# A change to a kernel

A Trainium2 kernel in raw Bass. Each change is traced through the code before it is run; then its result is given, and at the end why.

## The inputs

From the reference program:

~~~python
kernel_name = 'mk_adaln_d1_jaxref_r4_c55e5d'
_drawn_inputs = setup_inputs
def setup_inputs(seed: int=0):
    np.random.seed(seed)
    _w = jnp.asarray
    def _L0_attn_setup():
        import jax, jax.numpy as jnp
        import numpy as np
        B, T = (4, 512)
        D_MODEL = 256
        N_HEADS = 8
        HEAD_DIM = 64
        KV_LRANK = 64
        def _orthogonalize_per_head(w):
            chunks = w.reshape(N_HEADS, HEAD_DIM, D_MODEL)
            def ns(m):
                A = m @ m.T
                Bm = 1.5 * jnp.eye(HEAD_DIM, dtype=m.dtype) - 0.5 * A
                return Bm @ m
            return jax.vmap(ns)(chunks).reshape(w.shape)
        key = jax.random.key(seed)
        ks = jax.random.split(key, 6)
        def lin(k, out_dim, in_dim):
            bound = 1.0 / np.sqrt(in_dim)
            return jax.random.uniform(k, (out_dim, in_dim), jnp.float32, -bound, bound)
        Wq = _orthogonalize_per_head(lin(ks[0], N_HEADS * HEAD_DIM, D_MODEL))
        return {'x': jax.random.normal(ks[1], (B, T, D_MODEL), jnp.float32), 'Wq': Wq, 'Wkv_down': lin(ks[2], KV_LRANK, D_MODEL), 'Wk_up': lin(ks[3], N_HEADS * HEAD_DIM, KV_LRANK), 'Wv_up': lin(ks[4], N_HEADS * HEAD_DIM, KV_LRANK), 'Wo': lin(ks[5], D_MODEL, N_HEADS * HEAD_DIM)}
    _L0_attn_in = _L0_attn_setup()
    def _L0_ffn_setup():
        import jax, jax.numpy as jnp
        import numpy as np
        R = 64
        key = jax.random.key(seed)
        k1, k2, k3 = jax.random.split(key, 3)
        B, S, D_IN, D_OUT = (8, 1024, 256, 256)
        x = jax.random.normal(k1, (B, S, D_IN), dtype=jnp.float32)
        weight = jax.random.normal(k2, (D_OUT, D_IN), dtype=jnp.float32) * (1.0 / np.sqrt(D_IN))
        disha = jax.random.normal(k3, (R, D_OUT), dtype=jnp.float32) * 0.01
        return {'x': x, 'weight': weight, 'disha': disha}
    _L0_ffn_in = _L0_ffn_setup()
    _L0_c = _w((lambda *s: np.random.randn(*s).astype(np.float32) * 0.05)(16, 256))
    _L0_wmod = _w((lambda *s: np.random.randn(*s).astype(np.float32) * 0.05)(256, 6 * 256) * 256 ** (-0.5))
    _d = {'L0_attn_x': _L0_attn_in['x'], 'L0_attn_Wq': _L0_attn_in['Wq'], 'L0_attn_Wkv_down': _L0_attn_in['Wkv_down'], 'L0_attn_Wk_up': _L0_attn_in['Wk_up'], 'L0_attn_Wv_up': _L0_attn_in['Wv_up'], 'L0_attn_Wo': _L0_attn_in['Wo'], 'L0_ffn_weight': _L0_ffn_in['weight'], 'L0_ffn_disha': _L0_ffn_in['disha'], 'L0_c': _L0_c, 'L0_wmod': _L0_wmod}
    _x0 = _d['L0_attn_x']
    _d['L0_attn_x'] = jax.random.normal(jax.random.fold_in(jax.random.key(seed), 1), (16, 1024, 256), dtype=_x0.dtype)
    del _x0
    return _d
def setup_inputs(seed=0):
    import zlib
    import numpy as np
    out = dict(_drawn_inputs(seed))
    spreads = {}
    factors = {'L0_attn_Wq': 8.0,
     'L0_attn_Wkv_down': 8.0,
     'L0_attn_Wk_up': 8.0,
     'L0_attn_Wv_up': 8.0,
     'L0_attn_Wo': 8.0,
     'L0_ffn_weight': 5.997,
     'L0_ffn_disha': 37.496}
    for name, (base, spread) in spreads.items():
        noise = np.random.default_rng([zlib.crc32(name.encode()), seed]).standard_normal(out[name].shape)
        drawn = base * np.exp(spread * noise) if base else spread * noise
        out[name] = jnp.asarray(drawn.astype(out[name].dtype))
    for name, factor in factors.items():
        out[name] = (out[name] * factor).astype(out[name].dtype)
    return out
~~~

## The kernel

This version passes the check below. Parts that the changes do not touch are left out, as marked.

~~~python
from contextlib import ExitStack
from functools import lru_cache
import concourse.bass as bass
from concourse import mybir
P = 128
ALU = mybir.AluOpType
ACT = mybir.ActivationFunctionType
AX_X = mybir.AxisListType.X
F32 = mybir.dt.float32
F32R = mybir.dt.float32r
B, T, D = 16, 1024, 256
H, HD, R = 8, 64, 64
PAIRS = H // 2
HALF = T // 2
NT = T // P
NF = D // P
STEPS = H * NT
SCALE = float(HD) ** -0.5
EPS = 1e-5
GATE_FLOOR = 0.25
CHUNKS = 4
CT = NT // CHUNKS
RING = 4
ADDS = NT - 1
QUARTERS = 4
QR, QC = P // QUARTERS, T // QUARTERS
GROUPS = STEPS // NT
SPREAD_LAG, RECIP_LAG, OUT_LAG, BACK_LAG, MIX_LAG = 1, 2, 2, 3, 5
MIXED = 2
MAX_LAG = 48
AHEAD_LOAD, AHEAD_STATS, AHEAD_APPLY = 44, (48, 49, 50, 51), 53
NEXT_LOAD, NEXT_STATS, NEXT_APPLY = 61, (0, 1, 2, 3), 4
HALVES = (tuple(range(NT // 2, NT)), tuple(range(NT // 2)))
OUT_GATES_LOAD, OUT_GATE, OUT_HI, OUT_LO = 44, 52, 54, (56, 59)
FFN_GATE, FFN_HI, FFN_LO = (1, 8), (3, 9), (3, 11)
PLAN = {
    "query": (40, 42, 50, 58, STEPS, STEPS + 2, STEPS + 4, STEPS + 6),
    "norm_t": (8, 10, 16, 18),
    "latent": (26, 32),
    "values_t": (54, 60),
    "mixed_hi": (9, 16, 24, 40),
    "mixed_lo": (10, 17, 25, 41),
    "out_proj": (12, 14, 20, 22, 30, 36, 44, 46),
    "norm2": (16, 25, 38, 49),
    "norm2_t": (24, 34, 48, 56),
    "h2_split": (25, 35, 49, 57),
    "ffn": (28, 38, 52, 62),
}
def step_of(kind, i):
    if kind in PLAN:
        return PLAN[kind][i]
    return {
        "max_row": STEPS - NT + 1 + NT * i,
        "denominator": NT * (i + 1) + 3,
    }[kind]
LAST = {
    "mixed_hi": (1, 2, 5, 6),
    "mixed_lo": (1, 2, 5, 6),
    "out_proj": (2, 3, 4, 4, 8, 8, 10, 10),
    "norm2": (4, 5, 9, 11),
    "norm2_t": (7, 9, 12, 13),
    "h2_split": (7, 9, 12, 13),
    "ffn": (9, 11, 14, 15),
}
FIRST = {
    "norm_t": (1, 2, 3, 4),
    "latent": (6, 8),
    "query": (10, 12, 50, 58) + PLAN["query"][4:],
    "wo_t": (49, 51),
    "gate": (52,),
    "wo_fold": (53, 55, 56, 59),
    "values_t": (54, 60),
    "weight_t": (61, 62),
}
FOLDS = {"wo_t": (2, 1), "gate": (1, 1), "wo_fold": (4, 1), "weight_t": (2, 1)}
PIECES = {"norm_t": (2 * NF, 1), "latent": (2, 1), "values_t": (2, 1), "query": (2 * PAIRS, 1), "max_row": (GROUPS, 1),
          "denominator": (GROUPS, 0), "out_proj": (NT, -1), "norm2_t": (CHUNKS, -1), "ffn": (CHUNKS, -1)}
class Slot:
    def __init__(self, c, par, has_nn=True, has_n=True, has_c=True, has_o=True):
        self.c, self.n, self.o = c, c + 1, c - 1
        self.par = par
        self.has_nn, self.has_n, self.has_c, self.has_o = has_nn, has_n, has_c, has_o
        self.pieces = self._pieces()
    def _batch(self, which):
        return {1: (self.n, self.has_n), 0: (self.c, self.has_c), -1: (self.o, self.has_o)}[which]
    def step(self, kind, i):
        if kind in LAST and not self.has_c:
            return LAST[kind][i]
        if kind in FIRST and self.c < 0:
            return FIRST[kind][i]
        return step_of(kind, i)
    def _pieces(self):
        found = []
        for rank, (kind, (count, which)) in enumerate([*PIECES.items(), *(FOLDS.items() if self.c < 0 else ())]):
            for i in range(count):
                s = self.step(kind, i)
                w = which
                if s >= STEPS:
                    s, w = s - STEPS, which - 1
                batch, there = self._batch(w)
                if there:
                    found.append((s, rank, kind, i, w))
        return sorted(found)
    def at(self, s):
        return [(kind, i, self._batch(w)[0], w) for (t, _, kind, i, w) in self.pieces if t == s]
    def rooms(self):
        return FIRST_ROOMS if self.c < 0 else (0,) if self.has_c else LAST_ROOMS
    def place(self, kind, i):
        at = [(k, j) for (_, _, k, j, _) in self.pieces].index((kind, i))
        rooms = self.rooms()
        room = rooms[at % len(rooms)]
        return room, self.used(room) + at // len(rooms)
    def used(self, room):
        count = 0
        for c in range(-1, self.c):
            z = flagged(c)
            if room in z.rooms():
                count += len(range(z.rooms().index(room), len(z.pieces), len(z.rooms())))
        return count
    def max_item(self, s):
        if s >= MAX_LAG:
            return (self.n, s - MAX_LAG) if self.has_n else None
        return (self.c, STEPS - MAX_LAG + s) if self.has_c else None
@lru_cache(None)
def flagged(c):
    return Slot(c, c % 2, has_nn=c + 2 < B, has_n=c + 1 < B, has_c=0 <= c < B, has_o=c > 0)
FIRST_ROOMS = (0, 1, 2, 3)
LAST_ROOMS = (0, 4, 5, 6, 7, 2, 3)
ROOMS = 8
def first(z):
    return z.n == 0
def run_slots(eng, body):
    for c in range(-1, B + 1):
        body(flagged(c))
def need(eng, sem, count):
    if count > 0:
        eng.wait_ge(sem, count)
def need_alone(eng, sem, count):
    need(eng, sem, count)
    eng.nop(nofuse=True)
def adaln_block(nc, x, wq, wkv_down, wk_up, wv_up, wo, weight, disha, c, wmod, out):
    gates_dram = nc.dram_tensor("gates_scratch", [B, 2 * D], F32, kind="Internal").ap()
    recip_dram = nc.dram_tensor("recip_scratch", [2, T], F32, kind="Internal").ap()
    with ExitStack() as ctx:
        def sb(name, shape, dt=F32):
            return ctx.enter_context(nc.sbuf_tensor(name, shape, dt))
        def psum(name, shape):
            return ctx.enter_context(nc.psum_tensor(name, shape, F32))
        def sem(name):
            return ctx.enter_context(nc.semaphore(name))
        ps_scores = psum("ps_score", [P, T])
        ps_max = [psum(f"ps_max{i}", [P, T]) for i in range(2)]
        ps_mix = psum("ps_mix", [P, HALF])
        ps_side = psum("ps_side", [P, HALF])
        ps_score = [ps_scores[:, i * HALF:(i + 1) * HALF] for i in range(2)]
# ... lines 156 to 182 left out
        query = sb("query", [P, H, T], F32R)
        query_m = sb("query_m", [P, 2, T], F32R)
        neg_max = sb("neg_max", [P, STEPS])
        max_row = [sb(f"max_row{i}", [NT, P], F32R) for i in range(2)]
        probs = sb("probs", [P, RING, T])
        prob_sum = [sb(f"prob_sum{i}", [P, T]) for i in range(2)]
        recip = sb("recip", [P, HALF])
        denoms = sb("denoms", [P, HALF // R])
        denoms_r = sb("denoms_r", [P, HALF // R])
        prob_total = recip
        mixed = [sb(f"mixed{i}", [P, PAIRS, T]) for i in range(2)]
        mixed_hi = sb("mixed_hi", [P, PAIRS, CT * P], F32R)
        mixed_lo = sb("mixed_lo", [P, PAIRS, CT * P], F32R)
        x_mid = [sb(f"x_mid{i}", [P, CT, D]) for i in range(CHUNKS)]
        stats2 = [sb(f"stats2_{i}", [P, CT, 6]) for i in range(2)]
        moments2 = [sb(f"moments2_{i}", [P, CT, 2]) for i in range(2)]
        rstd2 = [sb(f"rstd2_{i}", [P, 3, CT]) for i in range(2)]
        x_norm2 = sb("x_norm2", [P, CT, D])
        gates = sb("gates", [P, 2, D])
        h2_t = sb("h2_t", [P, NF, CT * P])
        h2_hi = sb("h2_hi", [P, NF, CT * P], F32R)
        h2_lo = sb("h2_lo", [P, NF, CT * P], F32R)
        w_ffn_gated = x_norm2[:, :, :]
        stage = [m[:, :, :].rearrange("p a t -> p (a t)") for m in mixed]
        s_wmod = stage[0][:, 0:3072].rearrange("p (k n) -> p k n", k=NF)
        s_wo = stage[0][:, 3072:4096].rearrange("p (k n) -> p k n", k=NF)
        s_wq = stage[1][:, 0:1024].rearrange("p (k n) -> p k n", k=PAIRS)
# ... lines 210 to 222 left out
        def full(eng, z, kind, i, wait=need):
            room, count = z.place(kind, i)
            wait(eng, side_full[room], count + 1)
        def drained(eng, z, kind, i, wait=need):
            room, count = z.place(kind, i)
            wait(eng, side_drained[room], count + 1)
        def last_full(eng, z):
            for room in flagged(z.c - 1).rooms():
                need(eng, side_full[room], z.used(room))
        def last_drained(eng, z):
            for room in flagged(z.c - 1).rooms():
                need(eng, side_drained[room], z.used(room))
        def mixed_parts(z, i):
            if not z.has_c and i % 2:
                return [query_m[:, j, :].rearrange("p (k n) -> p k n", k=PAIRS) for j in range(2)]
            return mixed_hi[:, :, :], mixed_lo[:, :, :]
        def h2_parts(z, g):
            if not z.has_c and g % 2:
                return [t[:, :, 0:CT * P] for t in (h_whole, h_hi, h_lo)]
            return h2_t[:, :, :], h2_hi[:, :, :], h2_lo[:, :, :]
        def group_queries(g):
            p, half = divmod(g, 2)
            return query[:, 2 * p:2 * p + 2, half * HALF:(half + 1) * HALF]
        def normed2(z, g):
            if not z.has_c and g % 2:
                return values[0][:, :, :].rearrange("p k n -> p (k n)").rearrange("p (j d) -> p j d", j=CT)
            return x_norm2[:, :, :]
# ... lines 250 to 263 left out
        x_mid_loaded = [sem(f"x_mid_loaded{i}") for i in range(CHUNKS)]
# ... lines 265 to 274 left out
        side_drained = [sem(f"side_drained{r}") for r in range(ROOMS)]
# ... lines 276 to 282 left out
        mixed_split = sem("mixed_split")
        w_ffn_hi_done = sem("w_ffn_hi_done")
        w_ffn_split = sem("w_ffn_split")
        h2_hi_done = sem("h2_hi_done")
        h2_split = sem("h2_split")
        query_hi_done = sem("query_hi_done")
        key_hi_done = sem("key_hi_done")
        adds_done = sem("adds_done")
# ... lines 291 to 304 left out
        stats2_steps = sem("stats2_steps")
        rstd2_steps = sem("rstd2_steps")
        x_normed2 = sem("x_normed2")
# ... lines 308 to 395 left out
        def _(pe):
# ... lines 397 to 419 left out
            def project(side, rows, cols):
                products = [(w, h, f) for f in range(NF) for w, h in ((w_in_hi, h_hi), (w_in_hi, h_lo), (w_in_lo, h_hi))]
                for j, (w, h, f) in enumerate(products):
                    last = nc.tensor.matmul(side[:, :], w[:, f, rows], h[:, f, cols],
                                            start=(j == 0), stop=(j == len(products) - 1))
                return last
            def mix(z, s):
# ... lines 427 to 431 left out
                        need(pe, side_drained[1], z.used(1))
                for j in range(2):
                    last = nc.tensor.matmul(ps_mix[j * R:j * R + R, :], values[par][:, k, :],
                                     probs[:, s % RING, j * HALF:(j + 1) * HALF],
                                     start=(k == 0), stop=(k == NT - 1))
                if k == NT - 1:
                    last.then_inc(group_done, 1)
            def scores(z, s):
                g, k = divmod(s, NT)
# ... lines 441 to 477 left out
            def side_work(z, s):
                for kind, i, b, w in z.at(s):
# ... lines 480 to 521 left out
                    elif kind == "out_proj":
                        if i == 0:
                            need(pe, w_out_split, len(OUT_LO) * (b + 1))
                        g, j = divmod(i, CT)
                        need(pe, mixed_split, CHUNKS * b + g + 1)
                        need(pe, side_drained[room], count)
                        m_hi, m_lo = mixed_parts(z, g)
                        products = [(mp, wp, p) for p in range(PAIRS)
                                    for mp, wp in ((m_hi, w_out_hi), (m_lo, w_out_hi), (m_hi, w_out_lo))]
                        for q, (mp, wp, p) in enumerate(products):
                            last = nc.tensor.matmul(side[:, 0:D], mp[:, p, j * P:(j + 1) * P],
                                                    wp[:, p, :], start=(q == 0), stop=(q == len(products) - 1))
                    elif kind == "norm2_t":
                        need(pe, x_normed2, NT * b + CT * (i + 1))
                        need(pe, side_drained[room], count)
# ... lines 537 to 592 left out
            def slot(z):
                for s in range(STEPS):
                    scores(z, s)
                    maximum(z, s)
                    mixes(z, s)
                    side_work(z, s)
            run_slots(pe, slot)
        @block.scalar
        def _(act):
            act.wait_ge(c_loaded, 32)
            nc.scalar.activation(s_silu[:, 0, :, :], s_c, ACT.Exp, scale=-1.0).then_inc(exp_c_made, 1)
            def split_h2(z, g):
                drained(act, z, "norm2_t", g)
                old = g - 1 if z.has_c else g - 2
                if old >= 0:
                    full(act, z, "ffn", old)
                else:
                    last_full(act, z)
                whole, hi, lo = h2_parts(z, g)
                nc.scalar.activation(hi, whole, ACT.Copy).then_inc(h2_hi_done, 1)
            act.wait_ge(fold_a_kept, 6)
            nc.scalar.activation(w_in_hi[:, :, :], s_w_in, ACT.Copy).then_inc(w_hi_done, 1)
            def slot(z):
                for s in range(STEPS):
                    if z.has_c:
                        old = s - RING
                        go, ko = divmod(old, NT)
                        need(act, adds_done, ADDS * (GROUPS * z.c + go) + max(ko, 1))
                        for half in range(2):
                            need(act, scores_ready, 2 * (STEPS * z.c + s) + half + 1)
                            nc.scalar.activation(probs[:, s % RING, half * HALF:(half + 1) * HALF], ps_score[half],
                                                 ACT.Exp, scale=SCALE).then_inc(exps_done, 1)
                    if s % NT == 2 and (z.has_o if s < NT else z.has_c):
                        g, zg = (s // NT - 1, z) if s >= NT else (GROUPS - 1, flagged(z.o))
                        p, half = divmod(g, 2)
                        need(act, group_done, GROUPS * zg.c + g + 1)
                        nc.scalar.activation(mixed[zg.par][:, p, half * HALF:(half + 1) * HALF], ps_mix[:, :],
                                             ACT.Copy).then_inc(group_evacuated, 1)
                    if s == FFN_HI[z.has_c] and z.has_o:
                        need(act, ffn_gated, z.o + 1)
                        nc.scalar.activation(w_ffn_hi[:, :, :], w_ffn_gated, ACT.Copy).then_inc(w_ffn_hi_done, 1)
                    if s == OUT_HI and z.has_c:
                        need(act, out_gated, z.c + 1)
                        nc.scalar.activation(w_out_hi[:, :, :], w_out_gated[:, :, :], ACT.Copy).then_inc(w_out_hi_done, 1)
                    for g in range(CHUNKS):
                        if z.has_o and z.has_c and s == z.step("h2_split", g):
                            split_h2(z, g)
                    for g in range(CHUNKS):
                        if z.has_o and s == z.step("mixed_hi", g):
# ... lines 642 to 644 left out
                                need(act, group_mixed, GROUPS * (z.o + 1))
                            old = g - 1 if z.has_c else g - 2
                            if old >= 0:
                                for j in range(CT):
                                    full(act, z, "out_proj", CT * old + j)
                            else:
                                last_full(act, z)
                            nc.scalar.activation(mixed_parts(z, g)[0], mixed[1 - z.par][:, :, g * CT * P:(g + 1) * CT * P],
                                                 ACT.Copy).then_inc(mixed_hi_done, 1)
                    for kind, i, b, w in z.at(s):
                        room, count = z.place(kind, i)
                        side = rooms[room]
                        if kind == "query":
# ... lines 658 to 716 left out
        def _(pool):
# ... lines 718 to 724 left out
            def inverse_root(moments, rstd, steps, count):
                nc.gpsimd.tensor_scalar(rstd[:, 0, :], moments[:, :, 1], EPS, None, ALU.add).then_inc(steps, 1)
                nc.gpsimd.tensor_scalar(rstd[:, 2, :], moments[:, :, 0], -1.0, None, ALU.mult).then_inc(steps, 1)
                need(pool, steps, count + 2)
                n = rstd.shape[2]
                nc.gpsimd.tensor_tensor(out=rstd[:, 1, :], in0=rstd[:, 0, :], in1=minus_half[:, 0:n], op=ALU.pow).then_inc(steps, 1)
                need_alone(pool, steps, count + 3)
            def apply(n, part):
                tiles = HALVES[part]
                cols = slice(tiles[0], tiles[-1] + 1)
                need_alone(pool, stats1_steps, 2 * NT * n + NT * (part + 1))
                inverse_root(moments1[:, cols, :], rstd1[:, :, cols], rstd1_steps, 3 * (2 * n + part))
                for t in tiles:
                    nc.gpsimd.tensor_scalar(x_in[:, t, :], x_in[:, t, :], rstd1[:, 2, t:t + 1], rstd1[:, 1, t:t + 1],
                                            ALU.add, ALU.mult).then_inc(x_normed, 1)
# ... lines 740 to 754 left out
            def add_probs(z, s):
                g, k = divmod(s, NT)
                if k == 0:
                    return
                done = ADDS * (GROUPS * z.c + g) + k - 1
                total = prob_sum[g % 2]
                need(pool, exps_done, 2 * (STEPS * z.c + s + 1))
                if k > 1:
                    need(pool, adds_done, done)
                before = probs[:, (s - 1) % RING, :] if k == 1 else total[:, :]
                nc.gpsimd.tensor_tensor(out=total[:, :], in0=before, in1=probs[:, s % RING, :], op=ALU.add).then_inc(adds_done, 1)
            def slot(z):
                for s in range(STEPS):
                    if s == 0 and z.has_o:
                        add_probs(Slot(z.o, 1 - z.par), STEPS - 1)
                    if s > 0 and z.has_c:
                        add_probs(z, s - 1)
                    if s == NEXT_APPLY:
                        if z.has_o:
                            last_drained(pool, z)
                            nc.gpsimd.tensor_copy(mod2[:, :], mod_cols[:, z.o:z.o + 1, 4:8].rearrange("p b k -> p (b k)")).then_inc(mod2_set, 1)
                    if s == NEXT_APPLY and z.has_n:
                        if first(z):
                            apply(0, 0)
                        apply(z.n, 1)
                        last_drained(pool, z)
                        if first(z):
                            pool.wait_ge(mod_kept, 4)
                        nc.gpsimd.tensor_copy(mod1[:, :], mod_cols[:, z.n:z.n + 1, 0:4].rearrange("p b k -> p (b k)")).then_inc(mod1_set, 1)
                    if s == STEPS - 1 and first(z):
                        make_gates(z)
                    if s == (STEPS - 1 if first(z) else AHEAD_APPLY) and z.has_nn:
                        apply(z.n + 1, 0)
                    if s == FFN_GATE[z.has_c] and z.has_o:
                        need(pool, gates_loaded, 16 * (z.o + 1))
                        last_full(pool, z)
                        if z.o == 0:
                            for k in range(NF):
                                drained(pool, flagged(-1), "weight_t", k)
                        nc.gpsimd.tensor_tensor(out=w_ffn_gated[:, :, :], in0=w_ffn[:, :, :],
                                                in1=gates[:, 1:2, :].broadcast_to([P, NF, D]), op=ALU.mult).then_inc(ffn_gated, 1)
                    if s == OUT_GATE and z.has_c:
                        need(pool, gates_loaded, 16 * (z.c + 1))
                        if z.has_o:
                            full(pool, z, "out_proj", NT - 1)
                        else:
                            for i in range(4):
                                drained(pool, flagged(-1), "wo_fold", i)
                        nc.gpsimd.tensor_tensor(out=w_out_gated[:, :, :], in0=w_out[:, :, :],
                                                in1=gates[:, 0:1, :].broadcast_to([P, PAIRS, D]), op=ALU.mult).then_inc(out_gated, 1)
                    for g in range(CHUNKS):
                        if z.has_o and s == z.step("norm2", g):
                            old = g - 1 if z.has_c else g - 2
                            if old >= 0:
                                full(pool, z, "norm2_t", old, need_alone)
                            need_alone(pool, stats2_steps, 2 * (NT * z.o + CT * (g + 1)))
                            inverse_root(moments2[g % 2], rstd2[g % 2], rstd2_steps, 3 * (CHUNKS * z.o + g))
                            for j in range(CT):
                                nc.gpsimd.tensor_scalar(normed2(z, g)[:, j, :], x_mid[g][:, j, :], rstd2[g % 2][:, 2, j:j + 1],
                                                        rstd2[g % 2][:, 1, j:j + 1], ALU.add, ALU.mult).then_inc(x_normed2, 1)
            run_slots(pool, slot)
        @block.vector
        def _(dve):
            def statistics(n, part, i):
                t = HALVES[part][i]
                if i == 0:
                    need(dve, x_loaded[part], 16 * (n + 1))
                nc.vector.bn_stats(stats1[:, t, :], x_in[:, t, :]).then_inc(stats1_steps, 1)
                need_alone(dve, stats1_steps, 2 * (NT * n + NT // 2 * part + i) + 1)
                nc.vector.bn_aggr(moments1[:, t, :], stats1[:, t, :]).then_inc(stats1_steps, 1)
# ... lines 825 to 849 left out
            def divide(z, s):
                for kind, i, b, w in z.at(s - RECIP_LAG):
                    if kind == "denominator" and z.has_c:
                        need(dve, denoms_spread, 16 * QUARTERS * (GROUPS * b + i + 1))
                        need(dve, recips_out, 16 * (GROUPS * b + i))
                        nc.vector.reciprocal(denoms_r[:, :], denoms[:, :]).then_inc(recips_done, 1)
                zb = z if s >= MIX_LAG else flagged(z.c - 1)
                for kind, i, b, w in zb.at((s - MIX_LAG) % STEPS):
                    if kind == "denominator" and zb.has_c:
                        need(dve, recips_back, 32 * (GROUPS * b + i + 1))
                        need(dve, group_evacuated, GROUPS * b + i + 1)
                        mpar = zb.par if w == 0 else 1 - zb.par
                        p, half = divmod(i, 2)
                        raw = mixed[mpar][:, p, half * HALF:(half + 1) * HALF]
                        nc.vector.tensor_tensor(raw, raw, recip[:, :], ALU.mult).then_inc(group_mixed, 1)
            def divide_last(z, s):
                for kind, i, b, w in z.at(s):
                    if kind == "denominator" and not z.has_c:
                        room, count = z.place(kind, i)
                        need(dve, side_full[room], count + 1)
                        for q in range(CT):
                            cols = slice(q * QC, (q + 1) * QC)
                            done = recips_done if q < CT - 1 else side_drained[room]
                            nc.vector.reciprocal(recip[:, cols], rooms[room][:, cols]).then_inc(done, 1)
                        need(dve, group_evacuated, GROUPS * (b + 1))
                        for q in range(CT):
                            raw = mixed[1 - z.par][:, PAIRS - 1, HALF + q * QC:HALF + (q + 1) * QC]
                            if q < CT - 1:
                                need_alone(dve, recips_done, GROUPS * b + i + 1 + q)
                            else:
                                need_alone(dve, side_drained[room], count + 1)
                            nc.vector.tensor_tensor(raw, raw, recip[:, q * QC:(q + 1) * QC], ALU.mult).then_inc(group_mixed, 1)
            dve.wait_ge(w_hi_done, 1)
            nc.vector.tensor_tensor(w_in_lo[:, :, :], s_w_in, w_in_hi[:, :, :].bitcast(F32), ALU.subtract).then_inc(w_split, 1)
            def slot(z):
                for s in range(STEPS):
# ... lines 886 to 892 left out
                    if s == FFN_LO[z.has_c] and z.has_o:
                        need(dve, w_ffn_hi_done, z.o + 1)
                        nc.vector.tensor_tensor(w_ffn_lo[:, :, :], w_ffn_gated, w_ffn_hi[:, :, :].bitcast(F32),
                                                ALU.subtract).then_inc(w_ffn_split, 1)
                    if s in OUT_LO and z.has_c:
                        need(dve, w_out_hi_done, z.c + 1)
# ... lines 899 to 901 left out
                    for g in range(CHUNKS):
                        if z.has_o and s == z.step("mixed_lo", g):
                            need(dve, mixed_hi_done, CHUNKS * z.o + g + 1)
                            hi, lo = mixed_parts(z, g)
                            nc.vector.tensor_tensor(lo, mixed[1 - z.par][:, :, g * CT * P:(g + 1) * CT * P],
                                                    hi.bitcast(F32), ALU.subtract).then_inc(mixed_split, 1)
                    for kind, i, b, w in z.at(s - 1):
                        if kind == "norm_t":
# ... lines 910 to 912 left out
                            cols = slice(half * HALF, (half + 1) * HALF)
                            nc.vector.tensor_tensor(h_lo[:, f, cols], h_whole[:, i % 2, :], h_hi[:, f, cols].bitcast(F32),
                                                    ALU.subtract).then_inc(h_split, 1)
                    if z.has_n and not first(z) and s in NEXT_STATS:
                        statistics(z.n, 1, NEXT_STATS.index(s))
                    for i, t in enumerate(AHEAD_STATS):
                        if z.has_nn and s == (STEPS - 1 if first(z) else t):
                            statistics(z.n + 1, 0, i)
                    for g in range(CHUNKS):
                        if z.has_o and s == z.step("h2_split", g):
                            need(dve, h2_hi_done, CHUNKS * z.o + g + 1)
                            whole, hi, lo = h2_parts(z, g)
                            nc.vector.tensor_tensor(lo, whole, hi.bitcast(F32), ALU.subtract).then_inc(h2_split, 1)
                    for kind, i, b, w in z.at(s):
                        room, count = z.place(kind, i)
# ... lines 928 to 936 left out
                        elif kind == "latent":
                            need(dve, key_hi_done, 4 * b + 2 * (i + 1))
                            cols = slice(i * HALF, (i + 1) * HALF)
                            nc.vector.tensor_tensor(key_lo[1 - z.par][:, cols], side,
                                                    key_hi[1 - z.par][:, cols].bitcast(F32), ALU.subtract).then_inc(side_drained[room], 1)
                        elif kind == "weight_t":
                            need(dve, side_full[room], count + 1)
                            nc.vector.tensor_tensor(w_ffn[:, i, :], side[:, 0:D], s_disha, ALU.add).then_inc(side_drained[room], 1)
                        elif kind == "out_proj":
                            g, j = divmod(i, CT)
                            need(dve, side_full[room], count + 1)
                            need(dve, x_mid_loaded[g], 16 * (b + 1))
                            nc.vector.tensor_tensor(x_mid[g][:, j, :], side[:, 0:D], x_mid[g][:, j, :], ALU.add).then_inc(side_drained[room], 1)
                            need(dve, side_drained[room], count + 1)
                            if g >= 2:
                                need(dve, rstd2_steps, 3 * (CHUNKS * b + g - 1))
                            nc.vector.bn_stats(stats2[g % 2][:, j, :], x_mid[g][:, j, :]).then_inc(stats2_steps, 1)
                            need_alone(dve, stats2_steps, 2 * (NT * b + i) + 1)
                            nc.vector.bn_aggr(moments2[g % 2][:, j, :], stats2[g % 2][:, j, :]).then_inc(stats2_steps, 1)
                        elif kind == "ffn":
                            need(dve, side_full[room], count + 1)
                            nc.vector.tensor_tensor(x_mid[i][:, :, :], side.rearrange("p (j d) -> p j d", j=CT),
                                                    x_mid[i][:, :, :], ALU.add).then_inc(side_drained[room], 1)
            run_slots(dve, slot)
_INS = ['L0_attn_x', 'L0_attn_Wq', 'L0_attn_Wkv_down', 'L0_attn_Wk_up', 'L0_attn_Wv_up', 'L0_attn_Wo',
        'L0_ffn_weight', 'L0_ffn_disha', 'L0_c', 'L0_wmod']
_OUTS = [((B, T, D), 'float32')]
def kernel(**inputs):
# ... lines 965 to 970 left out
    for name in _INS:
        a = _np.ascontiguousarray(inputs[name])
        arrays[f"in_{name}_dram"] = a
        args.append(nc.dram_tensor(f"in_{name}_dram", a.shape, _mybir.dt.from_np(a.dtype), kind="ExternalInput").ap())
    for i, (shape, dtype) in enumerate(_OUTS):
        dt = _mybir.dt.from_np(_np.dtype(dtype))
        args.append(nc.dram_tensor(f"out_{i}_dram", shape, dt, kind="ExternalOutput").ap())
# ... lines 978 to 982 left out
~~~

## The check

Each version is built for the chip and then run in the instruction-level simulator with its race detector on. The run must end, and the outputs must be finite and agree with the reference within bounds. A version can fail by a data race, a semaphore race, a deadlock, NaN or inf, wrong values, a read of memory that it has not written, or a refusal by the build. The simulator fills memory that was never written with NaN and refuses most reads of bytes that still belong to an earlier tile.

## Change 1, to the kernel above

~~~diff
--- before.py
+++ after.py
@@ -20,43 +20,43 @@
 GATE_FLOOR = 0.25
 CHUNKS = 4
 CT = NT // CHUNKS
-RING = 4
+RING = 6
 ADDS = NT - 1
 QUARTERS = 4
 QR, QC = P // QUARTERS, T // QUARTERS
 GROUPS = STEPS // NT
-SPREAD_LAG, RECIP_LAG, OUT_LAG, BACK_LAG, MIX_LAG = 1, 2, 2, 3, 5
-MIXED = 2
+SPREAD_LAG, RECIP_LAG, OUT_LAG, BACK_LAG, MIX_LAG = 1, 2, 2, 3, 4
+MIXED = 4
 MAX_LAG = 48
-AHEAD_LOAD, AHEAD_STATS, AHEAD_APPLY = 44, (48, 49, 50, 51), 53
-NEXT_LOAD, NEXT_STATS, NEXT_APPLY = 61, (0, 1, 2, 3), 4
+AHEAD_LOAD, AHEAD_STATS, AHEAD_APPLY = 22, (29, 33, 37, 41), 43
+NEXT_LOAD, NEXT_STATS, NEXT_APPLY = 47, (1, 1, 1, 1), 2
 HALVES = (tuple(range(NT // 2, NT)), tuple(range(NT // 2)))
-OUT_GATES_LOAD, OUT_GATE, OUT_HI, OUT_LO = 44, 52, 54, (56, 59)
-FFN_GATE, FFN_HI, FFN_LO = (1, 8), (3, 9), (3, 11)
+OUT_GATES_LOAD, OUT_GATE, OUT_HI, OUT_LO = 8, 27, 45, (45, 49)
+FFN_GATE, FFN_HI, FFN_LO = (1, 3), (3, 5), (3, 5)
 PLAN = {
-    "query": (40, 42, 50, 58, STEPS, STEPS + 2, STEPS + 4, STEPS + 6),
-    "norm_t": (8, 10, 16, 18),
-    "latent": (26, 32),
-    "values_t": (54, 60),
-    "mixed_hi": (9, 16, 24, 40),
-    "mixed_lo": (10, 17, 25, 41),
-    "out_proj": (12, 14, 20, 22, 30, 36, 44, 46),
-    "norm2": (16, 25, 38, 49),
-    "norm2_t": (24, 34, 48, 56),
-    "h2_split": (25, 35, 49, 57),
-    "ffn": (28, 38, 52, 62),
+    "query": (32, 36, 40, 44, 48, 52, STEPS, STEPS + 4),
+    "norm_t": (8, 12, 16, 20),
+    "latent": (24, 28),
+    "values_t": (42, 46),
+    "mixed_hi": (6, 11, 15, 23),
+    "mixed_lo": (9, 13, 17, 25),
+    "out_proj": (10, 14, 22, 30),
+    "norm2": (11, 19, 35, 51),
+    "norm2_t": (18, 34, 50, 56),
+    "h2_split": (21, 37, 53, 57),
+    "ffn": (26, 38, 54, 62),
 }
 def step_of(kind, i):
     if kind in PLAN:
         return PLAN[kind][i]
     return {
-        "max_row": STEPS - NT + 1 + NT * i,
-        "denominator": NT * (i + 1) + 3,
+        "max_row": STEPS - NT + 5 + NT * i,
+        "denominator": NT * (i + 1) + 1,
     }[kind]
 LAST = {
     "mixed_hi": (1, 2, 5, 6),
     "mixed_lo": (1, 2, 5, 6),
-    "out_proj": (2, 3, 4, 4, 8, 8, 10, 10),
+    "out_proj": (2, 4, 8, 10),
     "norm2": (4, 5, 9, 11),
     "norm2_t": (7, 9, 12, 13),
     "h2_split": (7, 9, 12, 13),
@@ -65,7 +65,7 @@
 FIRST = {
     "norm_t": (1, 2, 3, 4),
     "latent": (6, 8),
-    "query": (10, 12, 50, 58) + PLAN["query"][4:],
+    "query": (10, 12, 50, 52, 57, 58) + PLAN["query"][6:],
     "wo_t": (49, 51),
     "gate": (52,),
     "wo_fold": (53, 55, 56, 59),
@@ -74,7 +74,7 @@
 }
 FOLDS = {"wo_t": (2, 1), "gate": (1, 1), "wo_fold": (4, 1), "weight_t": (2, 1)}
 PIECES = {"norm_t": (2 * NF, 1), "latent": (2, 1), "values_t": (2, 1), "query": (2 * PAIRS, 1), "max_row": (GROUPS, 1),
-          "denominator": (GROUPS, 0), "out_proj": (NT, -1), "norm2_t": (CHUNKS, -1), "ffn": (CHUNKS, -1)}
+          "denominator": (GROUPS, 0), "out_proj": (CHUNKS, -1), "norm2_t": (CHUNKS, -1), "ffn": (CHUNKS, -1)}
 class Slot:
     def __init__(self, c, par, has_nn=True, has_n=True, has_c=True, has_o=True):
         self.c, self.n, self.o = c, c + 1, c - 1
@@ -190,7 +190,7 @@
         denoms = sb("denoms", [P, HALF // R])
         denoms_r = sb("denoms_r", [P, HALF // R])
         prob_total = recip
-        mixed = [sb(f"mixed{i}", [P, PAIRS, T]) for i in range(2)]
+        mixed = sb("mixed", [P, 2 * PAIRS + 3, HALF])
         mixed_hi = sb("mixed_hi", [P, PAIRS, CT * P], F32R)
         mixed_lo = sb("mixed_lo", [P, PAIRS, CT * P], F32R)
         x_mid = [sb(f"x_mid{i}", [P, CT, D]) for i in range(CHUNKS)]
@@ -203,7 +203,7 @@
         h2_hi = sb("h2_hi", [P, NF, CT * P], F32R)
         h2_lo = sb("h2_lo", [P, NF, CT * P], F32R)
         w_ffn_gated = x_norm2[:, :, :]
-        stage = [m[:, :, :].rearrange("p a t -> p (a t)") for m in mixed]
+        stage = [probs[:, 2:, :].rearrange("p a t -> p (a t)"), mixed[:, :, :].rearrange("p a t -> p (a t)")]
         s_wmod = stage[0][:, 0:3072].rearrange("p (k n) -> p k n", k=NF)
         s_wo = stage[0][:, 3072:4096].rearrange("p (k n) -> p k n", k=NF)
         s_wq = stage[1][:, 0:1024].rearrange("p (k n) -> p k n", k=PAIRS)
@@ -240,6 +240,13 @@
             if not z.has_c and g % 2:
                 return [t[:, :, 0:CT * P] for t in (h_whole, h_hi, h_lo)]
             return h2_t[:, :, :], h2_hi[:, :, :], h2_lo[:, :, :]
+        def mixed_block(par, p, half):
+            base, count = (0, PAIRS + 1) if half == 0 else (PAIRS + 1, PAIRS + 2)
+            return mixed[:, base + (count - 1 - p if par else p), :]
+        def mixed_chunk(par, g):
+            base, count = (0, PAIRS + 1) if g < CHUNKS // 2 else (PAIRS + 1, PAIRS + 2)
+            at = base + (count - PAIRS if par else 0)
+            return mixed[:, at:at + PAIRS, (g % 2) * CT * P:(g % 2 + 1) * CT * P]
         def group_queries(g):
             p, half = divmod(g, 2)
             return query[:, 2 * p:2 * p + 2, half * HALF:(half + 1) * HALF]
@@ -432,7 +439,7 @@
                         need(pe, side_drained[1], z.used(1))
                 for j in range(2):
                     last = nc.tensor.matmul(ps_mix[j * R:j * R + R, :], values[par][:, k, :],
-                                     probs[:, s % RING, j * HALF:(j + 1) * HALF],
+                                     probs[:, (STEPS * z.c + s) % RING, j * HALF:(j + 1) * HALF],
                                      start=(k == 0), stop=(k == NT - 1))
                 if k == NT - 1:
                     last.then_inc(group_done, 1)
@@ -522,15 +529,16 @@
                     elif kind == "out_proj":
                         if i == 0:
                             need(pe, w_out_split, len(OUT_LO) * (b + 1))
-                        g, j = divmod(i, CT)
-                        need(pe, mixed_split, CHUNKS * b + g + 1)
-                        need(pe, side_drained[room], count)
-                        m_hi, m_lo = mixed_parts(z, g)
+                        need(pe, mixed_split, CHUNKS * b + i + 1)
+                        need(pe, side_drained[room], count)
+                        m_hi, m_lo = mixed_parts(z, i)
                         products = [(mp, wp, p) for p in range(PAIRS)
                                     for mp, wp in ((m_hi, w_out_hi), (m_lo, w_out_hi), (m_hi, w_out_lo))]
-                        for q, (mp, wp, p) in enumerate(products):
-                            last = nc.tensor.matmul(side[:, 0:D], mp[:, p, j * P:(j + 1) * P],
-                                                    wp[:, p, :], start=(q == 0), stop=(q == len(products) - 1))
+                        for j in range(CT):
+                            for q, (mp, wp, p) in enumerate(products):
+                                pair = PAIRS - 1 - p if (1 - z.par) else p
+                                last = nc.tensor.matmul(side[:, j * D:(j + 1) * D], mp[:, p, j * P:(j + 1) * P],
+                                                        wp[:, pair, :], start=(q == 0), stop=(q == len(products) - 1))
                     elif kind == "norm2_t":
                         need(pe, x_normed2, NT * b + CT * (i + 1))
                         need(pe, side_drained[room], count)
@@ -620,19 +628,23 @@
                         need(act, adds_done, ADDS * (GROUPS * z.c + go) + max(ko, 1))
                         for half in range(2):
                             need(act, scores_ready, 2 * (STEPS * z.c + s) + half + 1)
-                            nc.scalar.activation(probs[:, s % RING, half * HALF:(half + 1) * HALF], ps_score[half],
+                            nc.scalar.activation(probs[:, (STEPS * z.c + s) % RING, half * HALF:(half + 1) * HALF], ps_score[half],
                                                  ACT.Exp, scale=SCALE).then_inc(exps_done, 1)
                     if s % NT == 2 and (z.has_o if s < NT else z.has_c):
                         g, zg = (s // NT - 1, z) if s >= NT else (GROUPS - 1, flagged(z.o))
                         p, half = divmod(g, 2)
                         need(act, group_done, GROUPS * zg.c + g + 1)
-                        nc.scalar.activation(mixed[zg.par][:, p, half * HALF:(half + 1) * HALF], ps_mix[:, :],
+                        if zg.has_o and p > half:
+                            need(act, mixed_split, CHUNKS * zg.o + 2 * (half + 1))
+                        nc.scalar.activation(mixed_block(zg.par, p, half), ps_mix[:, :],
                                              ACT.Copy).then_inc(group_evacuated, 1)
                     if s == FFN_HI[z.has_c] and z.has_o:
                         need(act, ffn_gated, z.o + 1)
                         nc.scalar.activation(w_ffn_hi[:, :, :], w_ffn_gated, ACT.Copy).then_inc(w_ffn_hi_done, 1)
                     if s == OUT_HI and z.has_c:
                         need(act, out_gated, z.c + 1)
+                        if z.has_o:
+                            full(act, z, "out_proj", CHUNKS - 1)
                         nc.scalar.activation(w_out_hi[:, :, :], w_out_gated[:, :, :], ACT.Copy).then_inc(w_out_hi_done, 1)
                     for g in range(CHUNKS):
                         if z.has_o and z.has_c and s == z.step("h2_split", g):
@@ -645,13 +657,13 @@
                                 need(act, group_mixed, GROUPS * (z.o + 1))
                             old = g - 1 if z.has_c else g - 2
                             if old >= 0:
-                                for j in range(CT):
-                                    full(act, z, "out_proj", CT * old + j)
+                                full(act, z, "out_proj", old)
                             else:
                                 last_full(act, z)
-                            nc.scalar.activation(mixed_parts(z, g)[0], mixed[1 - z.par][:, :, g * CT * P:(g + 1) * CT * P],
+                            nc.scalar.activation(mixed_parts(z, g)[0], mixed_chunk(1 - z.par, g),
                                                  ACT.Copy).then_inc(mixed_hi_done, 1)
-                    for kind, i, b, w in z.at(s):
+                    late = z.has_c and s % MIXED == 2
+                    for kind, i, b, w in z.at(s - 1) * (z.has_c and s % MIXED == 3) + z.at(s) * (not late):
                         room, count = z.place(kind, i)
                         side = rooms[room]
                         if kind == "query":
@@ -761,8 +773,9 @@
                 need(pool, exps_done, 2 * (STEPS * z.c + s + 1))
                 if k > 1:
                     need(pool, adds_done, done)
-                before = probs[:, (s - 1) % RING, :] if k == 1 else total[:, :]
-                nc.gpsimd.tensor_tensor(out=total[:, :], in0=before, in1=probs[:, s % RING, :], op=ALU.add).then_inc(adds_done, 1)
+                now = STEPS * z.c + s
+                before = probs[:, (now - 1) % RING, :] if k == 1 else total[:, :]
+                nc.gpsimd.tensor_tensor(out=total[:, :], in0=before, in1=probs[:, now % RING, :], op=ALU.add).then_inc(adds_done, 1)
             def slot(z):
                 for s in range(STEPS):
                     if s == 0 and z.has_o:
@@ -795,9 +808,7 @@
                                                 in1=gates[:, 1:2, :].broadcast_to([P, NF, D]), op=ALU.mult).then_inc(ffn_gated, 1)
                     if s == OUT_GATE and z.has_c:
                         need(pool, gates_loaded, 16 * (z.c + 1))
-                        if z.has_o:
-                            full(pool, z, "out_proj", NT - 1)
-                        else:
+                        if not z.has_o:
                             for i in range(4):
                                 drained(pool, flagged(-1), "wo_fold", i)
                         nc.gpsimd.tensor_tensor(out=w_out_gated[:, :, :], in0=w_out[:, :, :],
@@ -808,6 +819,8 @@
                             if old >= 0:
                                 full(pool, z, "norm2_t", old, need_alone)
                             need_alone(pool, stats2_steps, 2 * (NT * z.o + CT * (g + 1)))
+                            if g == 0:
+                                need_alone(pool, w_ffn_split, z.o + 1)
                             inverse_root(moments2[g % 2], rstd2[g % 2], rstd2_steps, 3 * (CHUNKS * z.o + g))
                             for j in range(CT):
                                 nc.gpsimd.tensor_scalar(normed2(z, g)[:, j, :], x_mid[g][:, j, :], rstd2[g % 2][:, 2, j:j + 1],
@@ -860,7 +873,7 @@
                         need(dve, group_evacuated, GROUPS * b + i + 1)
                         mpar = zb.par if w == 0 else 1 - zb.par
                         p, half = divmod(i, 2)
-                        raw = mixed[mpar][:, p, half * HALF:(half + 1) * HALF]
+                        raw = mixed_block(mpar, p, half)
                         nc.vector.tensor_tensor(raw, raw, recip[:, :], ALU.mult).then_inc(group_mixed, 1)
             def divide_last(z, s):
                 for kind, i, b, w in z.at(s):
@@ -873,7 +886,7 @@
                             nc.vector.reciprocal(recip[:, cols], rooms[room][:, cols]).then_inc(done, 1)
                         need(dve, group_evacuated, GROUPS * (b + 1))
                         for q in range(CT):
-                            raw = mixed[1 - z.par][:, PAIRS - 1, HALF + q * QC:HALF + (q + 1) * QC]
+                            raw = mixed_block(1 - z.par, PAIRS - 1, 1)[:, q * QC:(q + 1) * QC]
                             if q < CT - 1:
                                 need_alone(dve, recips_done, GROUPS * b + i + 1 + q)
                             else:
@@ -903,7 +916,7 @@
                         if z.has_o and s == z.step("mixed_lo", g):
                             need(dve, mixed_hi_done, CHUNKS * z.o + g + 1)
                             hi, lo = mixed_parts(z, g)
-                            nc.vector.tensor_tensor(lo, mixed[1 - z.par][:, :, g * CT * P:(g + 1) * CT * P],
+                            nc.vector.tensor_tensor(lo, mixed_chunk(1 - z.par, g),
                                                     hi.bitcast(F32), ALU.subtract).then_inc(mixed_split, 1)
                     for kind, i, b, w in z.at(s - 1):
                         if kind == "norm_t":
@@ -913,8 +926,9 @@
                             cols = slice(half * HALF, (half + 1) * HALF)
                             nc.vector.tensor_tensor(h_lo[:, f, cols], h_whole[:, i % 2, :], h_hi[:, f, cols].bitcast(F32),
                                                     ALU.subtract).then_inc(h_split, 1)
-                    if z.has_n and not first(z) and s in NEXT_STATS:
-                        statistics(z.n, 1, NEXT_STATS.index(s))
+                    for i, t in enumerate(NEXT_STATS):
+                        if z.has_n and not first(z) and s == t:
+                            statistics(z.n, 1, i)
                     for i, t in enumerate(AHEAD_STATS):
                         if z.has_nn and s == (STEPS - 1 if first(z) else t):
                             statistics(z.n + 1, 0, i)
@@ -943,16 +957,17 @@
                             need(dve, side_full[room], count + 1)
                             nc.vector.tensor_tensor(w_ffn[:, i, :], side[:, 0:D], s_disha, ALU.add).then_inc(side_drained[room], 1)
                         elif kind == "out_proj":
-                            g, j = divmod(i, CT)
                             need(dve, side_full[room], count + 1)
-                            need(dve, x_mid_loaded[g], 16 * (b + 1))
-                            nc.vector.tensor_tensor(x_mid[g][:, j, :], side[:, 0:D], x_mid[g][:, j, :], ALU.add).then_inc(side_drained[room], 1)
+                            need(dve, x_mid_loaded[i], 16 * (b + 1))
+                            nc.vector.tensor_tensor(x_mid[i][:, :, :], side.rearrange("p (j d) -> p j d", j=CT),
+                                                    x_mid[i][:, :, :], ALU.add).then_inc(side_drained[room], 1)
                             need(dve, side_drained[room], count + 1)
-                            if g >= 2:
-                                need(dve, rstd2_steps, 3 * (CHUNKS * b + g - 1))
-                            nc.vector.bn_stats(stats2[g % 2][:, j, :], x_mid[g][:, j, :]).then_inc(stats2_steps, 1)
-                            need_alone(dve, stats2_steps, 2 * (NT * b + i) + 1)
-                            nc.vector.bn_aggr(moments2[g % 2][:, j, :], stats2[g % 2][:, j, :]).then_inc(stats2_steps, 1)
+                            if i >= 2:
+                                need(dve, rstd2_steps, 3 * (CHUNKS * b + i - 1))
+                            for j in range(CT):
+                                nc.vector.bn_stats(stats2[i % 2][:, j, :], x_mid[i][:, j, :]).then_inc(stats2_steps, 1)
+                                need_alone(dve, stats2_steps, 2 * (NT * b + CT * i + j) + 1)
+                                nc.vector.bn_aggr(moments2[i % 2][:, j, :], stats2[i % 2][:, j, :]).then_inc(stats2_steps, 1)
                         elif kind == "ffn":
                             need(dve, side_full[room], count + 1)
                             nc.vector.tensor_tensor(x_mid[i][:, :, :], side.rearrange("p (j d) -> p j d", j=CT),
~~~

### Trace

1. Hunks in order.
- Constants: RING 6, MIXED 4, MIX_LAG 4, new step tables, `out_proj` in CHUNKS pieces, `max_row` at 61+8i, denominator at 8(i+1)+1.
- `mixed`: one [P, 11, 512] tensor. `stage[0]` becomes `probs[:, 2:, :]`, `stage[1]` becomes `mixed`; `mixed_block` and `mixed_chunk` are new.
- PE: global ring index; `out_proj` writes both j into one `side`, with a reversed pair for odd batches.
- ACT: global ring index, waits on `mixed_split` and on the last `out_proj`, late drains at `s % MIXED == 2`.
- Pool: ring index; the `out_proj` wait leaves OUT_GATE; `w_ffn_split` is awaited at g == 0.
- DVE: new block views, four statistics at s=1, whole-chunk `out_proj` drain.
Bodies of `mixes`, `mix`, `scores`, `maximum`, `make_gates`, part of `side_work` and the DMA block are left out, so their waits are not judged.

2. Ring. STEPS=64 is not a multiple of 6, so all users must share the global index. The exp, the matmul and both add operands do. Does the exp wait for the adds? At c=0, s=0: old=-6, go=-1, ko=2, count 7·(-1)+2=-5, no wait. At s=6: old=0, count max(0,1)=1, the add reading slots 0 and 1. At c=1, s=0: global old 58, go=-1, ko=2, count 7·7+2=51, which is that add. At s=63: old=57, go=7, ko=1, so the first add of group 7. Each is the last add reading the replaced slot. The mix readers are covered only if the left-out `mixes` keeps up. Four mixes on a fixed residue would leave old entries consumed before `scores(z, s)`, and six slots suffice.

3. Staging in `probs`. `probs[:, 2:]` is 4·1024=4096 columns, exactly `s_wmod` (3072) plus `s_wo` (1024). Could exp at slot 0, s=2 overwrite a live `s_wo`? `wo_t` is at 49 and 51 and `gate` at 52 of slot -1, all PE pieces before slot 0's scores. The exp needs `scores_ready`, and the Trainium skill's TensorE page says matmuls complete in program order. Closed for those pieces.
`stage[1]` has 5632 columns against 4096 before. It is now overwritten from slot 0, s=10 rather than slot 1. The weight drain at 61 and 62 precedes DVE's statistics at slot 0, s=1; pool's `apply` waits on them, and `norm_t` at 8 consumes that result before the step-10 evacuation. That chain holds as far as printed.

4. Blocks of `mixed`. Half 0: even batch p→0..3, odd p→4..1. Half 1: even 5..8, odd 10..7. Chunks of an odd batch start at 1 and 7, so index j is pair 3-j; `pair = PAIRS - 1 - p if (1 - z.par)` matches, because batch o has parity 1-z.par.
Is an old chunk overwritten early? Odd p=0 half 0 takes free block 4; p=1 takes 3, old pair 3, and `p > half` waits for `CHUNKS * zg.o + 2`. In half 1, p=0 and 1 take 10 and 9, free; p=2 takes 8 and waits for 4·o+4. The even direction frees 0 and 5, 6 likewise. Group 2 evacuates at 26, chunk 1 splits at 13; group 5 at 50, chunk 3 splits at 25. No cycle. Group 7 at s=2 uses `zg = flagged(z.o)`, so its wait names the right batch.

5. `out_proj` pieces. Two groups of 256 fp32 columns fill one 2 KiB bank. The second `start=True` clears bits, not data, in the PSUM page's words, and the first group has already stopped. The drain reads all 512 columns after `side_full`. Statistics count: b=0, i=3, j=1 waits 2·7+1=15, the sixteenth increment's predecessor; right. `rstd2_steps` for i=2 needs pool's g=0 at step 11 before 22; i=3 needs 19 before 30.

6. Removed OUT_GATE wait. Pool at 27 rewrites `w_out_gated`; who read it last? DVE at 49 of the previous slot, and ACT at 45. Pool at 11 has waited on `stats2_steps` for chunk 0 of o, incremented by DVE after `side_full`, which PE raises only after `w_out_split` ≥ 2(b+1). Those increments follow both reads, so the dependency survives. `w_out_hi` itself is guarded by `full(act, z, "out_proj", CHUNKS - 1)` (step 30 before 45), and `w_out_lo` follows via `w_out_hi_done`.

7. `x_norm2` aliases `w_ffn_gated`. Gate at 3, hi and lo at 5, norm2 g=0 at 11 with `need_alone(pool, w_ffn_split, z.o + 1)`. The lo waited for the hi, so both reads are over. In the last slot gate 1, hi 3, lo 3, norm2 4; g odd uses `values[0]`. Next slot's gate has `last_full`. No hole.

8. Schedule cycles. The steady piece steps are distinct: 0,1,4,5,8,9,10,12,…,57,61,62. Split chain: mixed_hi 6, lo 9, out 10; hi 11 needs out 0 full at 10; 15 needs 14; 23 needs 22; out 3 at 30 needs lo 25. H2: 18/21/26, 34/37/38, 50/53/54, 56/57/62; each split needs the earlier ffn. ACT's late list runs step 42 pieces at 43 and 18 at 19, before the split at 21; 63 is a residue of 3, so none is lost. In the first and last slots `late` is false.
Pool reaching s needs only PE work of about s, and exp(s) needs pool near s-5, so six slots do not close a loop.

9. Group division. Denominator at 8(i+1)+1, evacuation at +2, multiply at +5 after `recips_back` and `group_evacuated`; group 7 multiplies at slot step 5 before mixed_hi at 6. For s<4 the previous slot's 60..63 hold no denominator. In the last slot `divide_last` waits on evacuation at 2; chunk 0 at 1 reads half 0 only. Its exact wait is partly left out.

10. Loads and query. AHEAD_LOAD 22 follows norm_t at 20; NEXT_LOAD 47 precedes use at s=1; their DMA waits are left out. Query i of n lands at 32..52, 64, 68, each after the old group's scores (8i+7) and before max at 48+8i. FIRST lists six in-slot values plus two. The gates load at 8 follows the FFN gate at 3; its wait is unprinted.

11. Space: `probs` +8 KiB, `mixed` 32→22 KiB, net -2 KiB per partition.

12. Weighing: no printed line yields a fault. The riskiest access is ACT's evacuation into a shared `mixed` block, closed by `need(act, mixed_split, CHUNKS * zg.o + 2 * (half + 1))`. What remains is unseen DMA ordering, chiefly the earlier gates load, where a race would be the failure. A pass is forecast.

Verdict before the run: it passes the check (chance of passing: 77 in 100).

### Result

The version passed the check.

## Why change 1 passed

A near version failed with a data race:

~~~text
RaceCondition: Single-core race (core 0)
WRITE(x_norm2) without proper synchronization with prior op READ(x_norm2) which is DVE instruction #2441, but this WRITE is only synchronized with DVE instructions through #2440.
Prior Instruction I-38812 : DVE TensorTensor wait:S[w_ffn_hi_done]>=16 out=[dt.float32r@w_ffn_lo_set:[[512, 128], [1, 512]]] in=[dt.float32@x_norm2_set:[[512, 128], [1, 512]], dt.float32@w_ffn_hi_set:[[512, 128], [1, 512]]] op=AluOpType.subtract  update:S[w_ffn_split]++1
[cut]
~~~

From that version to this one:

~~~diff
--- before.py
+++ after.py
@@ -820,4 +820,6 @@
                                 full(pool, z, "norm2_t", old, need_alone)
                             need_alone(pool, stats2_steps, 2 * (NT * z.o + CT * (g + 1)))
+                            if g == 0:
+                                need_alone(pool, w_ffn_split, z.o + 1)
                             inverse_root(moments2[g % 2], rstd2[g % 2], rstd2_steps, 3 * (CHUNKS * z.o + g))
                             for j in range(CT):
~~~

`w_ffn_gated = x_norm2[:, :, :]` makes the gated FFN weight and the second normalisation one buffer. Pool's norm2 for chunk 0 must therefore wait until DVE's `w_ffn_lo` subtract has read it.

In steady slots DVE subtracts at step 5 and makes the chunk-0 statistics at step 10, so Pool's `stats2_steps` wait already covers the read. In the last slot the subtract is at step 3 (`FFN_LO` with `has_c` false), while the merged `out_proj` piece 0 sits at step 2. The awaited statistics are then issued just before the subtract, and Pool writes at step 4.

The near version's message fits. The subtract waiting on `w_ffn_hi_done` at 16 belongs to `z.o` = 15, the last slot; it is DVE #2441, and Pool's write was ordered only through #2440, likely the last chunk-0 `bn_aggr`.

`need_alone(pool, w_ffn_split, z.o + 1)` waits on the subtract's own increment. ACT's read is covered too, because the subtract waited on `w_ffn_hi_done`.

The original kernel was protected by its `LAST` table: chunk 0's second piece was at step 3, and `slot` issues the subtract before that step's drains. The rule, that a write must be ordered after a prior read, comes from the message; the order comes from the code.

On a chip. No chip run of this version is shown, and a pass in the simulator leaves that open.

The trace in hindsight. The forecast was right. Step 7 decided it: it named the alias, quoted the `w_ffn_split` wait and gave the last slot's 1, 3, 3, 4. It did not say that this wait is indispensable there because `out_proj` 0 is at 2. Step 12 ranked the `mixed` evacuation as riskier.

One detail of step 3 is false: the exp at slot 0, s=2 writes `probs[:, 2]`, which is the start of `s_wmod`; `s_wo` is ring slot 5, first written at s=5. The conclusion stands, because all the pieces it names precede slot 0's scores on PE. No other false step was found. Recounted: the add counts -5, 1 and 51, staging 4096 and 5632, statistics wait 15, blocks 4..1 and 10..7, and net space -2 KiB all hold.

Steps 2, 3, 9 and 10 rested partly on left-out lines (`mixes`, the staging readers, the last-slot waits and DMA waits); the pass settles those doubts for the checker only.

To carry over. When pieces are merged or moved in a schedule with a separate table for the last slot, check for each aliased buffer that the awaited increment is still issued after the last read in that table. If it is not, a wait on the reader's own semaphore, as here, orders the write after that read.
